# A change to a kernel

A Trainium2 kernel in raw Bass. Each change is traced through the code before it is run; then its result is given, and at the end why.

## The inputs

From the reference program:

~~~python
kernel_name = 'mk_macaron_d1_jaxref_r8_faab82'
_drawn_inputs = setup_inputs
def setup_inputs(seed: int=0):
    np.random.seed(seed)
    _w = jnp.asarray
    def _L0_attn_setup():
        import jax, jax.numpy as jnp
        import numpy as np
        B, S, D = (2, 256, 256)
        H, HD = (16, 128)
        NEG_INF = -1e+30
        def _rope_tables(seq_len, head_dim):
            freqs = 1.0 / 10000.0 ** (np.arange(0, head_dim, 2, dtype=np.float32) / head_dim)
            pos = np.arange(seq_len, dtype=np.float32)
            ang = np.outer(pos, freqs)
            return (jnp.asarray(np.cos(ang)), jnp.asarray(np.sin(ang)))
        def _apply_rope(x, cos, sin):
            x1 = x[..., 0::2]
            x2 = x[..., 1::2]
            rx1 = x1 * cos - x2 * sin
            rx2 = x1 * sin + x2 * cos
            return jnp.stack([rx1, rx2], axis=-1).reshape(x.shape)
        key = jax.random.key(seed)
        ks = jax.random.split(key, 5)
        scale = 1.0 / np.sqrt(D)
        return {'x': jax.random.normal(ks[0], (B, S, D), dtype=jnp.float32), 'Wq': jax.random.normal(ks[1], (D, H * HD), dtype=jnp.float32) * scale, 'Wk': jax.random.normal(ks[2], (D, H * HD), dtype=jnp.float32) * scale, 'Wv': jax.random.normal(ks[3], (D, H * HD), dtype=jnp.float32) * scale, 'Wo': jax.random.normal(ks[4], (H * HD, D), dtype=jnp.float32) * scale}
    _L0_attn_in = _L0_attn_setup()
    def _L0_ffn_setup():
        import jax, jax.numpy as jnp
        import numpy as np
        NUM_EXPERTS = 4
        key = jax.random.key(seed)
        k1, k2, k3 = jax.random.split(key, 3)
        B, N, H = (8, 256, 256)
        E = NUM_EXPERTS
        I = H * 4 // E
        x = jax.random.normal(k1, (B, N, H), dtype=jnp.float32)
        gate_up_proj = jax.random.normal(k2, (E, H, 2 * I), dtype=jnp.float32) * 0.02
        down_proj = jax.random.normal(k3, (E, I, H), dtype=jnp.float32) * 0.02
        return {'x': x, 'gate_up_proj': gate_up_proj, 'down_proj': down_proj}
    _L0_ffn_in = _L0_ffn_setup()
    _d = {'L0_attn_x': _L0_attn_in['x'], 'L0_attn_Wq': _L0_attn_in['Wq'], 'L0_attn_Wk': _L0_attn_in['Wk'], 'L0_attn_Wv': _L0_attn_in['Wv'], 'L0_attn_Wo': _L0_attn_in['Wo'], 'L0_ffn_gate_up_proj': _L0_ffn_in['gate_up_proj'], 'L0_ffn_down_proj': _L0_ffn_in['down_proj']}
    _x0 = _d['L0_attn_x']
    _d['L0_attn_x'] = jax.random.normal(jax.random.fold_in(jax.random.key(seed), 1), (4, 1024, 256), dtype=_x0.dtype)
    del _x0
    return _d
def setup_inputs(seed=0):
    import zlib
    import numpy as np
    out = dict(_drawn_inputs(seed))
    spreads = {}
    factors = {'L0_ffn_gate_up_proj': 3.498, 'L0_ffn_down_proj': 3.497}
    for name, (base, spread) in spreads.items():
        noise = np.random.default_rng([zlib.crc32(name.encode()), seed]).standard_normal(out[name].shape)
        drawn = base * np.exp(spread * noise) if base else spread * noise
        out[name] = jnp.asarray(drawn.astype(out[name].dtype))
    for name, factor in factors.items():
        out[name] = (out[name] * factor).astype(out[name].dtype)
    return out
~~~

## The kernel

This version passes the check below. Parts that the changes do not touch are left out, as marked.

~~~python
from contextlib import ExitStack
import concourse.bass as bass
import numpy as np
from concourse import mybir
ALU = mybir.AluOpType
ACT = mybir.ActivationFunctionType
AX = mybir.AxisListType
F32 = mybir.dt.float32
F32R = mybir.dt.float32r
P = 128
B, S, D = 4, 1024, 256
H, HD = 16, 128
E, I = 4, 256
EPS = 1e-5
NEG = -1e30
KT = D // P
CH = 512
NCH = S // CH
NT = S // P
PAIRS = H // 2
NPAIR = B * PAIRS
HALF = HD // 2
CTX_LO_DONE_CREDIT = 1
EXP_DONE_CREDIT = 3
INNER_DONE_CREDIT = 2
INNER_LO_CREDIT = 2
OUT_ADDED_CREDIT = 1
OUT_FILLED_CREDIT = 1
P_TURNED_CREDIT = 3
PT_LO_DONE_CREDIT = 2
STORED_CREDIT = 16
XNT_STORED_CREDIT = 32
Y_ADDED_CREDIT = 2
Y_DONE_CREDIT = 2
def passes(hi_a, lo_a, hi_b, lo_b):
    return (hi_a, hi_b), (hi_a, lo_b), (lo_a, hi_b)
def f(ap):
    return ap.bitcast(F32)
def ffn_stage(nc, tag, src, dst, gate_up, down, ident, xnt):
    post = xnt is not None
    with ExitStack() as ctx:
        def sb(name, shape, dt=F32):
            return ctx.enter_context(nc.sbuf_tensor(tag + name, shape, dt))
        def ps(name, shape):
            return ctx.enter_context(nc.psum_tensor(tag + name, shape, F32))
        def signal(name):
            return ctx.enter_context(nc.semaphore(tag + name))
# ... lines 48 to 59 left out
        xt_hi = sb("xt_hi", [P, KT, E, NCH, P], F32R)
        xt_lo = sb("xt_lo", [P, KT, E, NCH, P], F32R)
# ... lines 62 to 102 left out
        dve_own = signal("dve_own")
# ... lines 104 to 120 left out
            def batch(k, last):
                if not last:
                    sp.wait_ge(res_copied, k + 1)
                    sp.sem_inc(sp_own, 1)
                    sp.dma_start(x_in[:, :, :, :], src[k + 1].rearrange("(c p e) d -> p c e d", c=NCH, e=E)).then_inc(x_loaded, 16)
                sp.wait_ge(y_added, E * k + E + Y_ADDED_CREDIT)
                sp.sem_inc(sp_own, 1)
                sp.dma_start(dst[k].rearrange("(c p e) d -> p c e d", c=NCH, e=E), x_out[:, :, :, :]).then_inc(stored, 16)
                if post:
                    sp.wait_ge(turned_lo, groups * k + (8 if last else 12))
                    sp.sem_inc(sp_own, 1)
                    sp.dma_start(xnt[k, 0], f(xo_hi[:, :, :])).then_inc(xnt_stored, 16)
                    sp.dma_start(xnt[k, 1], f(xo_lo[:, :, :])).then_inc(xnt_stored, 16)
# ... lines 134 to 147 left out
            def batch(k, last):
                for e in range(E):
                    pool.wait_ge(inner_hi, E * k + e + 1)
                    pool.wait_ge(y_done, E * k + e - 1 + Y_DONE_CREDIT)
                    pool.tensor_tensor(in_lo[:, e % 2].rearrange("p a b -> p (a b)"), inner[:, e % 2],
                                       f(in_hi[:, e % 2].rearrange("p a b -> p (a b)")), ALU.subtract).then_inc(inner_lo, 1)
                    if e == 0 and not last:
                        root(norms * k + 1, 0)
                if post:
                    root(norms * k + (1 if last else 2), 1)
# ... lines 158 to 321 left out
            def batch(k, last):
                pe.wait_ge(turned_lo, groups * k + 4)
                gate_up_of(k, 0)
                gate_up_of(k, 1)
                down_of(k, 0)
                gate_up_of(k, 2)
                down_of(k, 1)
                gate_up_of(k, 3)
                down_of(k, 2)
                if not last:
                    turn_in(norms * k + 1, groups * k + 4)
                down_of(k, 3)
                if post:
                    turn_out(norms * k + (1 if last else 2), groups * k + (4 if last else 8))
# ... lines 336 to 341 left out
STEPS = 2 * NT
def chunks(s):
    h, i = divmod(s, NT)
    first = 12 * h + (i if i < 4 else 4 + 2 * (i - 4))
    return [(first + c, c, min(CH, P * (i + 1) - CH * c)) for c in range(i // 4 + 1)]
NCHUNK = sum(len(chunks(s)) for s in range(STEPS))
QKV_FILLS = {3 + n: f for n, f in enumerate([("q", 0), ("q", 1), ("q", 2), ("q", 3), ("k", 0), ("k", 1), ("k", 2),
                                             ("k", 3), ("v", 0), ("v", 1), ("v", 2), ("v", 3)])}
OUT_FILLS = {0: 0, 1: 1, 4: 2, 5: 3, 8: 4, 9: 5, 12: 6, 13: 7}
FILLS = []
for _s in range(STEPS):
    if _s in QKV_FILLS:
        FILLS.append(QKV_FILLS[_s])
    if _s in OUT_FILLS:
        FILLS.append(("o", OUT_FILLS[_s]))
WEIGHTS = [(0, "q"), (3, "k"), (6, "o"), (7, "v")]
W_INDEX = {w: n for n, (_, w) in enumerate(WEIGHTS)}
RDEN_BEFORE = 1
W_BEFORE = 3
def bank(kind, idx, m):
    if isinstance(m, int) and m == 0:
        return idx % 2
    return FILLS.index((kind, idx)) % 2
def attention_stage(nc, src, dst, xnt, wq, wk, wv, wo, rope, mask, ident):
    with ExitStack() as ctx:
        def sb(name, shape, dt=F32):
            return ctx.enter_context(nc.sbuf_tensor(name, shape, dt))
        def ps(name, shape):
            return ctx.enter_context(nc.psum_tensor(name, shape, F32))
        def signal(name):
            return ctx.enter_context(nc.semaphore(name))
# ... lines 373 to 375 left out
        xt_hi = sb("xt_hi", [P, KT, S], F32R)
        xt_lo = sb("xt_lo", [P, KT, S], F32R)
        x = sb("x", [P, NT, D])
        cs = sb("cs", [P, 4, 2, 256])
        msk = sb("msk", [P, P])
# ... lines 381 to 384 left out
        qk_raw = sb("qk_raw", [P, 2, 2, S])
        qk_hi = sb("qk_hi", [P, 2, 2, S], F32R)
        qk_lo = sb("qk_lo", [P, 2, 2, S], F32R)
# ... lines 388 to 395 left out
        part_max = sb("part_max", [P, 2, 4])
        neg_max = sb("neg_max", [P, 4])
# ... lines 398 to 400 left out
        ps_s = ps("ps_s", [P, 3, CH])
        ps_t = ps("ps_t", [P, 2, CH])
        ps_c = ps("ps_c", [P, CH])
        ps_f = ps("ps_f", [P, 2, CH])
        const_in = signal("const_in")
        raw_in = {w: signal(f"raw_in_{w}") for w in "qkvo"}
        q_scaled = signal("q_scaled")
        w_hi_done = signal("w_hi_done")
        w_lo_done = signal("w_lo_done")
        xt_in = signal("xt_in")
        x_in = [signal(f"x_in{c}") for c in range(2)]
        x_out = [signal(f"x_out{c}") for c in range(2)]
        zeroed = signal("zeroed")
        qk_filled = signal("qk_filled")
        v_filled = signal("v_filled")
        out_filled = signal("out_filled")
        prod_done = signal("prod_done")
        rot_done = signal("rot_done")
        parted = signal("parted")
        shifted = [signal(f"shifted{g}") for g in range(4)]
        qk_hi_done = signal("qk_hi_done")
        qk_lo_done = signal("qk_lo_done")
# ... lines 423 to 425 left out
        scored = signal("scored")
        part_done = signal("part_done")
        max_done = signal("max_done")
        exp_done = signal("exp_done")
        p_turned = signal("p_turned")
# ... lines 431 to 439 left out
        dve_own = signal("dve_own")
        def batches(eng, body):
            with eng.Fori(0, B) as b:
                body(b * PAIRS, b, "first")
                with eng.Fori(1, PAIRS - 1) as p:
                    body(b * PAIRS + p, b, "middle")
                body(b * PAIRS + PAIRS - 1, b, "last")
        def weight_view(t, w):
            return t[:, :, :].rearrange("p k (two f) -> p k two f", two=2) if w in "qk" else t[:, :, :]
        def raw_view(w):
            return raw[w][:, :, :].rearrange("p k (f two) -> p k two f", two=2) if w in "qk" else raw[w][:, :, :]
        block = ctx.enter_context(nc.Block())
        @block.sync
        def _(sp):
            w_dram = {"q": wq, "k": wk, "v": wv}
            def load_raw(w, pair):
                if w == "o":
                    view = wo[bass.ds(pair * 2 * HD, 2 * HD), :].rearrange("(h p) d -> p h d", p=P)
                else:
                    view = w_dram[w][:, bass.ds(pair * 2 * HD, 2 * HD)].rearrange("(k p) n -> p k n", p=P)
                sp.dma_start(raw[w][:, :, :], view).then_inc(raw_in[w], 16)
            def load_xt(batch):
                sp.dma_start(f(xt_hi[:, :, :]), xnt[batch, 0]).then_inc(xt_in, 16)
                sp.dma_start(f(xt_lo[:, :, :]), xnt[batch, 1]).then_inc(xt_in, 16)
            def shift(m, g):
                sp.wait_ge(rot_done, 8 * m + 2 * g + 2)
                sp.sem_inc(sp_own, 1)
                kind, cols = g // 2, slice(CH * (g % 2), CH * (g % 2) + CH)
                sp.dma_start(qk_raw[HALF:P, kind, 1, cols], qk_raw[HALF:P, kind, 0, cols]).then_inc(parted, 16)
                sp.dma_start(qk_raw[0:HALF, kind, 1, cols], rot2[HALF:P, g % 2]).then_inc(shifted[g], 16)
                sp.wait_ge(parted, 16 * (4 * m + g + 1))
                sp.sem_inc(sp_own, 1)
                sp.dma_start(qk_raw[HALF:P, kind, 0, cols], rot2[0:HALF, g % 2]).then_inc(shifted[g], 16)
            def rows(t, b, c):
                return t[b].rearrange("(t p) d -> p t d", p=P)[:, 4 * c:4 * c + 4]
            def turn_over_x(n, b, c, store):
                sp.wait_ge(out_added, 8 * n + 2 * c + 2 + OUT_ADDED_CREDIT)
                sp.sem_inc(sp_own, 1)
                if store:
                    sp.dma_start(rows(dst, b - 1, c), x[:, 4 * c:4 * c + 4]).then_inc(x_out[c], 16)
                    sp.wait_ge(x_out[c], 16 * b)
                    sp.sem_inc(sp_own, 1)
                sp.dma_start(x[:, 4 * c:4 * c + 4], rows(src, b, c)).then_inc(x_in[c], 16)
            def body(n, b, p, kind, store=True):
                def next_raw(w, at):
                    sp.wait_ge(w_lo_done, W_BEFORE + 4 * n + W_INDEX[w] + 1)
                    sp.sem_inc(sp_own, 1)
                    load_raw(w, (p + at) % PAIRS)
                if kind == "last":
                    sp.wait_ge(v_filled, 4 * n + 4)
                    sp.sem_inc(sp_own, 1)
                    load_xt((b + 1) % B)
                next_raw("q", 2)
                if kind == "first":
                    turn_over_x(n, b, 0, store)
                next_raw("k", 2)
                shift(n + 1, 0)
                if kind == "first":
                    turn_over_x(n, b, 1, store)
                shift(n + 1, 1)
                next_raw("o", 1)
                next_raw("v", 2)
                shift(n + 1, 2)
                shift(n + 1, 3)
            def batch(b, store):
                body(b * PAIRS, b, 0, "first", store)
                with sp.Fori(1, PAIRS - 1) as p:
                    body(b * PAIRS + p, b, p, "middle")
                body(b * PAIRS + PAIRS - 1, b, PAIRS - 1, "last")
# ... lines 509 to 511 left out
            sp.dma_start(cs[:, :, :, :], rope).then_inc(const_in, 16)
            sp.dma_start(msk[:, :], mask).then_inc(const_in, 16)
            sp.dma_start(idn[:, :], ident).then_inc(const_in, 16)
            load_raw("o", 0)
            for n, w in enumerate("qkv"):
                sp.wait_ge(w_lo_done, n + 1)
                load_raw(w, 1)
            for g in range(4):
                shift(0, g)
            batch(0, False)
            with sp.Fori(1, B) as b:
                batch(b, True)
            for c in range(2):
                sp.wait_ge(out_added, 8 * NPAIR + 2 * c + 2 + OUT_ADDED_CREDIT)
                sp.dma_start(rows(dst, B - 1, c), x[:, 4 * c:4 * c + 4]).then_inc(x_out[c], 16)
            for c in range(2):
                sp.wait_ge(x_out[c], 16 * B)
            for w in "qkvo":
                sp.wait_ge(raw_in[w], 16 * (NPAIR + (1 if w == "o" else 2)))
        @block.gpsimd
        def _(pool):
            def weight_lo(w, count, used, n_used):
                pool.wait_ge(w_hi_done, count)
                if used is not None:
                    pool.wait_ge(used, n_used)
                pool.tensor_tensor(weight_view(w_lo[w], w), raw_view(w), weight_view(f(w_hi[w][:, :, :]), w),
                                   ALU.subtract).then_inc(w_lo_done, 1)
            def rotate(m, idx):
                kind, t = divmod(idx, 4)
                g = idx // 2
                cols = slice(256 * t, 256 * t + 256)
                pool.wait_ge(prod_done, 8 * m + idx + 1)
                if idx % 2 == 0:
                    before = 32 * (m + 1) if g >= 2 else 32 * m
                    if not (isinstance(before, int) and before == 0):
                        pool.wait_ge(shifted[(g + 2) % 4], before)
                pool.tensor_tensor(qk_raw[:, kind, 0, cols], prod_a[:, idx % 2, 0], prod_a[:, idx % 2, 1], ALU.subtract)
                pool.tensor_tensor(rot2[:, g % 2, 256 * (t % 2):256 * (t % 2) + 256], prod_b[:, idx % 2, 0],
                                   prod_b[:, idx % 2, 1], ALU.add).then_inc(rot_done, 1)
            def qk_low(m, h, kind):
                pool.wait_ge(qk_hi_done, 4 * m + 2 * h + kind + 1)
                pool.tensor_tensor(qk_lo[:, kind, h], qk_raw[:, kind, h], f(qk_hi[:, kind, h]),
                                   ALU.subtract).then_inc(qk_lo_done, 1)
            def v_low(m, h):
                pool.wait_ge(v_hi_done, 2 * m + h + 1)
                cols = slice(HD * h, HD * h + HD)
                pool.tensor_tensor(v_lo[:, :, cols], v_raw[:, :, cols], f(v_hi[:, :, cols]),
                                   ALU.subtract).then_inc(v_lo_done, 1)
            def body(n, b, kind_of_body):
                for s in range(STEPS):
                    if s == 0:
                        qk_low(n, 1, 0)
                    if s == 1:
                        qk_low(n, 1, 1)
                    if s == 2:
                        v_low(n, 0)
                    if s == 3:
                        pool.wait_ge(qk_lo_done, 4 * n + 4)
                    if 3 <= s < 11:
                        rotate(n + 1, s - 3)
                    if s == 5:
                        v_low(n, 1)
                    if s in (12, 13):
                        qk_low(n + 1, 0, s - 12)
                    for idx, (step, w) in enumerate(WEIGHTS):
                        if step == s:
                            used, count = {"q": (qk_filled, 8 * n + 4), "k": (qk_filled, 8 * n + 8),
                                           "v": (v_filled, 4 * n + 4), "o": (out_filled, 8 * n + 4)}[w]
                            weight_lo(w, W_BEFORE + 4 * n + idx + 1, used, count)
            pool.memset(f(pt_hi[1][:, :, :]), 0.0).then_inc(zeroed, 1)
            pool.memset(f(v_lo[:, :, HD:]), 0.0).then_inc(zeroed, 1)
            for n, w in enumerate("qkv"):
                weight_lo(w, n + 1, None, 0)
            for idx in range(8):
                rotate(0, idx)
            for kind in range(2):
                qk_low(0, 0, kind)
            batches(pool, body)
        @block.scalar
        def _(act):
            def v_copy(m, idx):
                act.wait_ge(v_filled, 4 * m + idx + 1)
                act.activation(v_raw[:, 2 * idx:2 * idx + 2].rearrange("p t d -> p (t d)"), ps_f[:, bank("v", idx, m)],
                               ACT.Copy).then_inc(v_raw_done, 1)
            def qk_high(m, h, kind, n_scored):
                act.wait_ge(rot_done, 8 * m + 4 * kind + 4)
                for g in (2 * kind, 2 * kind + 1):
                    act.wait_ge(shifted[g], 32 * (m + 1))
                if n_scored is not None:
                    act.wait_ge(scored, n_scored)
                act.activation(qk_hi[:, kind, h], qk_raw[:, kind, h], ACT.Copy).then_inc(qk_hi_done, 1)
            def v_high(m, h, sig, n):
                act.wait_ge(v_raw_done, 4 * m + 4)
                act.wait_ge(sig, n)
                cols = slice(HD * h, HD * h + HD)
                act.activation(v_hi[:, :, cols], v_raw[:, :, cols], ACT.Copy).then_inc(v_hi_done, 1)
            def exps(n, s, slot_used=True):
                act.wait_ge(max_done, STEPS * n + s + 1)
                if slot_used:
                    before = chunks(s - 2)[-1][0] if s >= 2 else chunks(s - 2 + STEPS)[-1][0] - NCHUNK
                    act.wait_ge(p_turned, NCHUNK * n + before + 1 + P_TURNED_CREDIT)
                h, i = divmod(s, NT)
                for ci, c, k in chunks(s):
                    act.activation(probs[:, s % 2, CH * c:CH * c + k], ps_s[:, ci % 3, 0:k], ACT.Exp,
                                   bias=neg_max[:, s % 4:s % 4 + 1],
                                   accum_out=den[:, h, i, c:c + 1]).then_inc(exp_done, 1)
# ... lines 618 to 622 left out
            def ctx_high(n, k):
                act.wait_ge(pv_done, 4 * n + k + 1)
                act.wait_ge(out_filled, 8 * n + 2 * k + 2 + OUT_FILLED_CREDIT)
                act.activation(ctx_hi[:, :], ps_c[:, :], ACT.Copy).then_inc(ctx_hi_done, 1)
            def body(n, b, kind_of_body):
                for s in range(STEPS):
                    if s in QKV_FILLS and QKV_FILLS[s][0] == "v":
                        if QKV_FILLS[s][1] == 0:
                            act.wait_ge(v_lo_done, 2 * n + 2)
                        v_copy(n + 1, QKV_FILLS[s][1])
                    for ci, c, k in chunks(s):
                        pt_high(n, s, ci, c, k)
                    if s + 1 < STEPS:
                        exps(n, s + 1)
                    else:
                        exps(n + 1, 0)
                    if s % 4 == 3:
                        ctx_high(n, s // 4)
                    for step, w in WEIGHTS:
                        if step == s:
                            if w == "q":
                                act.wait_ge(q_scaled, n + 2)
                                act.wait_ge(qk_filled, 8 * n + 4)
                            else:
                                act.wait_ge(raw_in[w], 16 * n + (16 if w == "o" else 32))
                                used, count = {"k": (qk_filled, 8 * n + 8), "v": (v_filled, 4 * n + 4),
                                               "o": (out_filled, 8 * n + 4)}[w]
                                act.wait_ge(used, count)
                            act.activation(weight_view(w_hi[w], w), raw_view(w), ACT.Copy).then_inc(w_hi_done, 1)
                    if s in (0, 1):
                        qk_high(n, 1, s, NCHUNK * n + 1)
                    if s == 2:
                        v_high(n, 0, p_turned, NCHUNK * n + 1)
                    if s == 5:
                        v_high(n, 1, pv_done, 4 * n + 1)
                    if s in (12, 13):
                        qk_high(n + 1, 0, s - 12, NCHUNK * n + NCHUNK // 2)
            act.sem_inc(exp_done, EXP_DONE_CREDIT)
            for w in "qkv":
                if w == "q":
                    act.wait_ge(q_scaled, 1)
                else:
                    act.wait_ge(raw_in[w], 16)
                act.activation(weight_view(w_hi[w], w), raw_view(w), ACT.Copy).then_inc(w_hi_done, 1)
            for idx in range(4):
                v_copy(0, idx)
            for kind in range(2):
                qk_high(0, 0, kind, None)
            exps(0, 0, False)
            batches(act, body)
            for k in range(1):
                ctx_high(NPAIR, 0)
        @block.vector
        def _(dve):
            def scale_q(m):
                dve.wait_ge(raw_in["q"], 16 * (m + 1))
                dve.tensor_scalar(raw["q"][:, :, :], raw["q"][:, :, :], float(1.0 / np.sqrt(HD)), None,
                                  ALU.mult).then_inc(q_scaled, 1)
            def products(m, idx):
                kind, t = divmod(idx, 4)
                pair = ps_f[:, bank("qk"[kind], t, m)].rearrange("p (a n) -> p a n", a=2)
                dve.wait_ge(qk_filled, 8 * m + idx + 1)
                before = 8 * m + idx - 1
                if not (isinstance(before, int) and before <= 0):
                    dve.wait_ge(rot_done, before)
                dve.tensor_tensor(prod_a[:, idx % 2], pair, cs[:, t], ALU.mult)
                dve.tensor_tensor(prod_b[:, idx % 2], pair, cs[:, t, ::-1], ALU.mult).then_inc(prod_done, 1)
            parts = [0]
            for s in range(STEPS):
                i = s % NT
                parts.append(parts[-1] + (1 if i == 0 else 2 if i <= 4 else 3))
            def maxima(n, s):
                i = s % NT
                at = 0
                done = (0 if isinstance(n, int) and n == 0 else parts[STEPS] * n) + parts[s]
                for ci, c, k in chunks(s):
                    dve.wait_ge(scored, NCHUNK * n + ci + 1)
                    diagonal = c == i // 4
                    if diagonal:
                        dve.sem_inc(dve_own, 1)
                        own = ps_s[:, ci % 3, k - P:k]
                        dve.tensor_tensor_reduce(own, own, msk[:, :], 1.0, -3e38, ALU.add, ALU.max,
                                                 part_max[:, s % 2, at:at + 1]).then_inc(part_done, 1)
                        at += 1
                        k -= P
                    if k:
                        dve.tensor_reduce(part_max[:, s % 2, at:at + 1], ps_s[:, ci % 3, 0:k], AX.X, ALU.max)\
                           .then_inc(part_done, 1)
                        at += 1
                dve.wait_ge(part_done, done + at)
                dve.tensor_reduce(neg_max[:, s % 4:s % 4 + 1], part_max[:, s % 2, 0:at], AX.X, ALU.max,
                                  negate=True).then_inc(max_done, 1)
            def pt_low(n, s, ci, c, k):
                i = s % NT
                at = (slice(4 * c, 4 * c + k // P), slice(P * (i % 4), P * (i % 4) + P))
                dve.wait_ge(pt_hi_done, NCHUNK * n + ci + 1)
                dve.tensor_tensor(pt_lo[i // 4][:, at[0], at[1]], ps_t[:, ci % 2, 0:k].rearrange("p (j q) -> p j q", q=P),
                                  f(pt_hi[i // 4][:, at[0], at[1]]), ALU.subtract).then_inc(pt_lo_done, 1)
            def ctx_low(n, k):
                dve.wait_ge(ctx_hi_done, 4 * n + k + 1)
# ... lines 723 to 734 left out
            def add_out(n, w, kind):
                h = 1 if w < 4 else 0
                dve.wait_ge(out_filled, 8 * n + w + 1 + OUT_FILLED_CREDIT)
                for u in range(2):
                    t = 4 * (w // 2 % 2) + 2 * (w % 2) + u
                    last = dve.scalar_tensor_tensor(out=x[:, t], in0=ps_f[:, bank("o", w, n), D * u:D * u + D],
                                                    scalar=rden[:, h, t:t + 1], in1=x[:, t], op0=ALU.mult, op1=ALU.add)
                last.then_inc(out_added, 1)
            def body(n, b, kind_of_body):
                for s in range(STEPS):
                    if s == 0:
                        scale_q(n + 1)
                    if s in QKV_FILLS and QKV_FILLS[s][0] != "v":
                        kind, t = QKV_FILLS[s]
                        products(n + 1, 4 * "qk".index(kind) + t)
                    work = chunks(s)
                    pt_low(n, s, *work[0])
                    if s + 1 < STEPS:
                        maxima(n, s + 1)
                    else:
                        maxima(n + 1, 0)
                    if len(work) > 1:
                        pt_low(n, s, *work[1])
                    if s in OUT_FILLS:
# ... lines 759 to 776 left out
            dve.wait_ge(const_in, 48)
            for idx in range(8):
                products(0, idx)
            maxima(0, 0)
            batches(dve, body)
            add_out(NPAIR, 0, None)
            add_out(NPAIR, 1, None)
# ... lines 784 to 787 left out
        def _(pe):
            def bank_free(n, kind, idx):
                at = FILLS.index((kind, idx)) - 2
                before, j = FILLS[at]
                back = 1 if at < 0 else 0
                if before == "o":
                    pe.wait_ge(out_added, 8 * (n - back) + j + 1 + OUT_ADDED_CREDIT)
                elif before == "v":
                    pe.wait_ge(v_raw_done, 4 * (n + 1 - back) + j + 1)
                else:
                    pe.wait_ge(prod_done, 8 * (n + 1 - back) + 4 * "qk".index(before) + j + 1)
            def fill(m, kind, idx):
                out = ps_f[:, bank(kind, idx, m)]
                if kind == "v":
# ... lines 802 to 855 left out
            def body(n, b, kind_of_body):
                for s in range(STEPS):
                    h, i = divmod(s, NT)
                    m, nxt = (n, s + 1) if s + 1 < STEPS else (n + 1, 0)
                    if s == STEPS - 1:
                        pe.wait_ge(qk_lo_done, 4 * m + 2)
                    if s == NT - 1:
                        pe.wait_ge(qk_lo_done, 4 * n + 4)
                    scores(m, nxt, 0)
                    if s in QKV_FILLS:
                        kind, idx = QKV_FILLS[s]
                        if kind == "q" and idx == 0 and kind_of_body == "last":
                            pe.wait_ge(xt_in, 32 * b + 64)
                        if idx == 0:
                            pe.wait_ge(w_lo_done, W_BEFORE + 4 * n + W_INDEX[kind] + 1)
                        bank_free(n, kind, idx)
                        fill(n + 1, kind, idx)
                    if i == 0:
                        pe.wait_ge(ctx_lo_done, 4 * n + 2 * h + CTX_LO_DONE_CREDIT)
                        pe.wait_ge(pt_lo_done, NCHUNK * n + 12 * h + PT_LO_DONE_CREDIT)
                    if i == 4:
                        pe.wait_ge(ctx_lo_done, 4 * n + 2 * h + 1 + CTX_LO_DONE_CREDIT)
# ... lines 878 to 895 left out
                        turn(n, s, 1)
            pe.sem_inc(out_filled, OUT_FILLED_CREDIT)
            pe.sem_inc(p_turned, P_TURNED_CREDIT)
            pe.wait_ge(xt_in, 32)
            order = [(kind, idx) for kind in "qkv" for idx in range(4)]
            for at, (kind, idx) in enumerate(order):
                if idx == 0:
                    pe.wait_ge(w_lo_done, "qkv".index(kind) + 1)
                if at >= 2:
                    before, j = order[at - 2]
                    if before == "v":
                        pe.wait_ge(v_raw_done, j + 1)
                    else:
                        pe.wait_ge(prod_done, 4 * "qk".index(before) + j + 1)
                fill(0, kind, idx)
            pe.wait_ge(const_in, 48)
            pe.wait_ge(qk_lo_done, 2)
            scores(0, 0, 0)
            pe.wait_ge(v_raw_done, 4)
# ... lines 915 to 937 left out
_INS = ['L0_attn_x', 'L0_attn_Wq', 'L0_attn_Wk', 'L0_attn_Wv', 'L0_attn_Wo', 'L0_ffn_gate_up_proj', 'L0_ffn_down_proj']
def macaron(nc, x, wq, wk, wv, wo, gate_up, down, rope, mask, ident, out):
    x1 = nc.dram_tensor("x1", [B, S, D], F32).ap()
    x2 = nc.dram_tensor("x2", [B, S, D], F32).ap()
    xnt = nc.dram_tensor("xnt", [B, 2, P, KT * S], F32).ap().rearrange("b h p (k t) -> b h p k t", k=KT)
# ... lines 943 to 945 left out
def kernel(**inputs):
# ... lines 947 to 952 left out
    for name, value in [(name, inputs[name]) for name in _INS] + list(constants().items()):
        a = _np.ascontiguousarray(value)
        arrays[f"in_{name}_dram"] = a
        args.append(nc.dram_tensor(f"in_{name}_dram", a.shape, _mybir.dt.from_np(a.dtype), kind="ExternalInput").ap())
    args.append(nc.dram_tensor("out_0_dram", (B, S, D), F32, kind="ExternalOutput").ap())
# ... lines 958 to 961 left out
~~~

## The check

Each version is built for the chip and then run in the instruction-level simulator with its race detector on. The run must end, and the outputs must be finite and agree with the reference within bounds. A version can fail by a data race, a semaphore race, a deadlock, NaN or inf, wrong values, a read of memory that it has not written, or a refusal by the build. The simulator fills memory that was never written with NaN and refuses most reads of bytes that still belong to an earlier tile.

## Change 1, to the kernel above

~~~diff
--- before.py
+++ after.py
@@ -345,8 +345,9 @@
     first = 12 * h + (i if i < 4 else 4 + 2 * (i - 4))
     return [(first + c, c, min(CH, P * (i + 1) - CH * c)) for c in range(i // 4 + 1)]
 NCHUNK = sum(len(chunks(s)) for s in range(STEPS))
-QKV_FILLS = {3 + n: f for n, f in enumerate([("q", 0), ("q", 1), ("q", 2), ("q", 3), ("k", 0), ("k", 1), ("k", 2),
-                                             ("k", 3), ("v", 0), ("v", 1), ("v", 2), ("v", 3)])}
+QK_ORDER = [("q", 0), ("q", 1), ("k", 0), ("k", 1), ("q", 2), ("q", 3), ("k", 2), ("k", 3)]
+QKV_ORDER = QK_ORDER + [("v", 0), ("v", 1), ("v", 2), ("v", 3)]
+QKV_FILLS = dict(zip((2, 3, 4, 5, 6, 7, 10, 11, 12, 13, 14, 15), QKV_ORDER))
 OUT_FILLS = {0: 0, 1: 1, 4: 2, 5: 3, 8: 4, 9: 5, 12: 6, 13: 7}
 FILLS = []
 for _s in range(STEPS):
@@ -354,10 +355,14 @@
         FILLS.append(QKV_FILLS[_s])
     if _s in OUT_FILLS:
         FILLS.append(("o", OUT_FILLS[_s]))
-WEIGHTS = [(0, "q"), (3, "k"), (6, "o"), (7, "v")]
+WEIGHTS = [(1, "v"), (6, "o"), (8, "q"), (12, "k")]
 W_INDEX = {w: n for n, (_, w) in enumerate(WEIGHTS)}
+W_FIRST = ["q", "k", "v", "q", "k"]
+W_BEFORE = len(W_FIRST)
+QK_SPLITS = [(0, 0, 1, 0, 0), (1, 0, 1, 1, 0), (3, 0, 1, 0, 1), (6, 0, 1, 1, 1),
+             (8, 1, 0, 0, 0), (9, 1, 0, 1, 0), (13, 1, 0, 0, 1), (14, 1, 0, 1, 1)]
+QK_BEFORE = 4
 RDEN_BEFORE = 1
-W_BEFORE = 3
 def bank(kind, idx, m):
     if isinstance(m, int) and m == 0:
         return idx % 2
@@ -407,7 +412,7 @@
         q_scaled = signal("q_scaled")
         w_hi_done = signal("w_hi_done")
         w_lo_done = signal("w_lo_done")
-        xt_in = signal("xt_in")
+        xt_in = [signal(f"xt_in{half}") for half in range(2)]
         x_in = [signal(f"x_in{c}") for c in range(2)]
         x_out = [signal(f"x_out{c}") for c in range(2)]
         zeroed = signal("zeroed")
@@ -459,12 +464,14 @@
                     view = w_dram[w][:, bass.ds(pair * 2 * HD, 2 * HD)].rearrange("(k p) n -> p k n", p=P)
                 sp.dma_start(raw[w][:, :, :], view).then_inc(raw_in[w], 16)
             def load_xt(batch):
-                sp.dma_start(f(xt_hi[:, :, :]), xnt[batch, 0]).then_inc(xt_in, 16)
-                sp.dma_start(f(xt_lo[:, :, :]), xnt[batch, 1]).then_inc(xt_in, 16)
+                for half in range(2):
+                    toks = slice(CH * half, CH * half + CH)
+                    sp.dma_start(f(xt_hi[:, :, toks]), xnt[batch, 0][:, :, toks]).then_inc(xt_in[half], 16)
+                    sp.dma_start(f(xt_lo[:, :, toks]), xnt[batch, 1][:, :, toks]).then_inc(xt_in[half], 16)
             def shift(m, g):
                 sp.wait_ge(rot_done, 8 * m + 2 * g + 2)
                 sp.sem_inc(sp_own, 1)
-                kind, cols = g // 2, slice(CH * (g % 2), CH * (g % 2) + CH)
+                kind, cols = g % 2, slice(CH * (g // 2), CH * (g // 2) + CH)
                 sp.dma_start(qk_raw[HALF:P, kind, 1, cols], qk_raw[HALF:P, kind, 0, cols]).then_inc(parted, 16)
                 sp.dma_start(qk_raw[0:HALF, kind, 1, cols], rot2[HALF:P, g % 2]).then_inc(shifted[g], 16)
                 sp.wait_ge(parted, 16 * (4 * m + g + 1))
@@ -489,18 +496,18 @@
                     sp.wait_ge(v_filled, 4 * n + 4)
                     sp.sem_inc(sp_own, 1)
                     load_xt((b + 1) % B)
-                next_raw("q", 2)
+                next_raw("v", 2)
                 if kind == "first":
                     turn_over_x(n, b, 0, store)
-                next_raw("k", 2)
                 shift(n + 1, 0)
                 if kind == "first":
                     turn_over_x(n, b, 1, store)
                 shift(n + 1, 1)
                 next_raw("o", 1)
-                next_raw("v", 2)
                 shift(n + 1, 2)
+                next_raw("q", 3)
                 shift(n + 1, 3)
+                next_raw("k", 3)
             def batch(b, store):
                 body(b * PAIRS, b, 0, "first", store)
                 with sp.Fori(1, PAIRS - 1) as p:
@@ -513,9 +520,9 @@
             sp.dma_start(msk[:, :], mask).then_inc(const_in, 16)
             sp.dma_start(idn[:, :], ident).then_inc(const_in, 16)
             load_raw("o", 0)
-            for n, w in enumerate("qkv"):
+            for n, w in enumerate(W_FIRST):
                 sp.wait_ge(w_lo_done, n + 1)
-                load_raw(w, 1)
+                load_raw(w, 1 + n // 3)
             for g in range(4):
                 shift(0, g)
             batch(0, False)
@@ -527,7 +534,7 @@
             for c in range(2):
                 sp.wait_ge(x_out[c], 16 * B)
             for w in "qkvo":
-                sp.wait_ge(raw_in[w], 16 * (NPAIR + (1 if w == "o" else 2)))
+                sp.wait_ge(raw_in[w], 16 * (NPAIR + {"q": 3, "k": 3, "v": 2, "o": 1}[w]))
         @block.gpsimd
         def _(pool):
             def weight_lo(w, count, used, n_used):
@@ -537,10 +544,12 @@
                 pool.tensor_tensor(weight_view(w_lo[w], w), raw_view(w), weight_view(f(w_hi[w][:, :, :]), w),
                                    ALU.subtract).then_inc(w_lo_done, 1)
             def rotate(m, idx):
-                kind, t = divmod(idx, 4)
                 g = idx // 2
+                kind, t = "qk".index(QK_ORDER[idx][0]), QK_ORDER[idx][1]
                 cols = slice(256 * t, 256 * t + 256)
                 pool.wait_ge(prod_done, 8 * m + idx + 1)
+                if idx % 2 == 0 and not isinstance(m, int):
+                    pool.wait_ge(qk_lo_done, QK_BEFORE + 8 * (m - 1) + g + 1)
                 if idx % 2 == 0:
                     before = 32 * (m + 1) if g >= 2 else 32 * m
                     if not (isinstance(before, int) and before == 0):
@@ -548,9 +557,10 @@
                 pool.tensor_tensor(qk_raw[:, kind, 0, cols], prod_a[:, idx % 2, 0], prod_a[:, idx % 2, 1], ALU.subtract)
                 pool.tensor_tensor(rot2[:, g % 2, 256 * (t % 2):256 * (t % 2) + 256], prod_b[:, idx % 2, 0],
                                    prod_b[:, idx % 2, 1], ALU.add).then_inc(rot_done, 1)
-            def qk_low(m, h, kind):
-                pool.wait_ge(qk_hi_done, 4 * m + 2 * h + kind + 1)
-                pool.tensor_tensor(qk_lo[:, kind, h], qk_raw[:, kind, h], f(qk_hi[:, kind, h]),
+            def qk_low(count, h, kind, half):
+                toks = slice(CH * half, CH * half + CH)
+                pool.wait_ge(qk_hi_done, count)
+                pool.tensor_tensor(qk_lo[:, kind, h, toks], qk_raw[:, kind, h, toks], f(qk_hi[:, kind, h, toks]),
                                    ALU.subtract).then_inc(qk_lo_done, 1)
             def v_low(m, h):
                 pool.wait_ge(v_hi_done, 2 * m + h + 1)
@@ -559,33 +569,29 @@
                                    ALU.subtract).then_inc(v_lo_done, 1)
             def body(n, b, kind_of_body):
                 for s in range(STEPS):
-                    if s == 0:
-                        qk_low(n, 1, 0)
-                    if s == 1:
-                        qk_low(n, 1, 1)
+                    for j, (step, _, h, kind, half) in enumerate(QK_SPLITS):
+                        if step == s:
+                            qk_low(QK_BEFORE + 8 * n + j + 1, h, kind, half)
+                    if s in QKV_FILLS and QKV_FILLS[s][0] != "v":
+                        rotate(n + 1, QK_ORDER.index(QKV_FILLS[s]))
                     if s == 2:
                         v_low(n, 0)
-                    if s == 3:
-                        pool.wait_ge(qk_lo_done, 4 * n + 4)
-                    if 3 <= s < 11:
-                        rotate(n + 1, s - 3)
                     if s == 5:
                         v_low(n, 1)
-                    if s in (12, 13):
-                        qk_low(n + 1, 0, s - 12)
                     for idx, (step, w) in enumerate(WEIGHTS):
                         if step == s:
-                            used, count = {"q": (qk_filled, 8 * n + 4), "k": (qk_filled, 8 * n + 8),
-                                           "v": (v_filled, 4 * n + 4), "o": (out_filled, 8 * n + 4)}[w]
+                            used, count = {"v": (v_filled, 4 * n + 4), "o": (out_filled, 8 * n + 4 + OUT_FILLED_CREDIT),
+                                           "q": (qk_filled, 8 * n + 14), "k": (qk_filled, 8 * n + 16)}[w]
                             weight_lo(w, W_BEFORE + 4 * n + idx + 1, used, count)
             pool.memset(f(pt_hi[1][:, :, :]), 0.0).then_inc(zeroed, 1)
             pool.memset(f(v_lo[:, :, HD:]), 0.0).then_inc(zeroed, 1)
-            for n, w in enumerate("qkv"):
-                weight_lo(w, n + 1, None, 0)
-            for idx in range(8):
-                rotate(0, idx)
-            for kind in range(2):
-                qk_low(0, 0, kind)
+            for n, w in enumerate(W_FIRST):
+                if n == 3:
+                    for idx in range(8):
+                        rotate(0, idx)
+                    for j in range(4):
+                        qk_low(j + 1, 0, j % 2, j // 2)
+                weight_lo(w, n + 1, qk_filled if n >= 3 else None, 8)
             batches(pool, body)
         @block.scalar
         def _(act):
@@ -593,13 +599,14 @@
                 act.wait_ge(v_filled, 4 * m + idx + 1)
                 act.activation(v_raw[:, 2 * idx:2 * idx + 2].rearrange("p t d -> p (t d)"), ps_f[:, bank("v", idx, m)],
                                ACT.Copy).then_inc(v_raw_done, 1)
-            def qk_high(m, h, kind, n_scored):
-                act.wait_ge(rot_done, 8 * m + 4 * kind + 4)
-                for g in (2 * kind, 2 * kind + 1):
-                    act.wait_ge(shifted[g], 32 * (m + 1))
+            def qk_high(m, h, kind, half, n_scored):
+                g = 2 * half + kind
+                toks = slice(CH * half, CH * half + CH)
+                act.wait_ge(rot_done, 8 * m + 2 * g + 2)
+                act.wait_ge(shifted[g], 32 * (m + 1))
                 if n_scored is not None:
                     act.wait_ge(scored, n_scored)
-                act.activation(qk_hi[:, kind, h], qk_raw[:, kind, h], ACT.Copy).then_inc(qk_hi_done, 1)
+                act.activation(qk_hi[:, kind, h, toks], qk_raw[:, kind, h, toks], ACT.Copy).then_inc(qk_hi_done, 1)
             def v_high(m, h, sig, n):
                 act.wait_ge(v_raw_done, 4 * m + 4)
                 act.wait_ge(sig, n)
@@ -630,48 +637,48 @@
                         if QKV_FILLS[s][1] == 0:
                             act.wait_ge(v_lo_done, 2 * n + 2)
                         v_copy(n + 1, QKV_FILLS[s][1])
+                    m, nxt = (n, s + 1) if s + 1 < STEPS else (n + 1, 0)
+                    if len(chunks(nxt)) == 1:
+                        exps(m, nxt)
                     for ci, c, k in chunks(s):
                         pt_high(n, s, ci, c, k)
-                    if s + 1 < STEPS:
-                        exps(n, s + 1)
-                    else:
-                        exps(n + 1, 0)
+                    if len(chunks(nxt)) > 1:
+                        exps(m, nxt)
                     if s % 4 == 3:
                         ctx_high(n, s // 4)
                     for step, w in WEIGHTS:
                         if step == s:
                             if w == "q":
-                                act.wait_ge(q_scaled, n + 2)
-                                act.wait_ge(qk_filled, 8 * n + 4)
+                                act.wait_ge(q_scaled, n + 3)
                             else:
-                                act.wait_ge(raw_in[w], 16 * n + (16 if w == "o" else 32))
-                                used, count = {"k": (qk_filled, 8 * n + 8), "v": (v_filled, 4 * n + 4),
-                                               "o": (out_filled, 8 * n + 4)}[w]
-                                act.wait_ge(used, count)
+                                act.wait_ge(raw_in[w], 16 * n + {"v": 32, "o": 16, "k": 48}[w])
+                            used, count = {"v": (v_filled, 4 * n + 4), "o": (out_filled, 8 * n + 4 + OUT_FILLED_CREDIT),
+                                           "q": (qk_filled, 8 * n + 14), "k": (qk_filled, 8 * n + 16)}[w]
+                            act.wait_ge(used, count)
                             act.activation(weight_view(w_hi[w], w), raw_view(w), ACT.Copy).then_inc(w_hi_done, 1)
-                    if s in (0, 1):
-                        qk_high(n, 1, s, NCHUNK * n + 1)
+                    for step, ahead, h, kind, half in QK_SPLITS:
+                        if step == s:
+                            qk_high(n + ahead, h, kind, half, NCHUNK * n + (NCHUNK // 2 if ahead else 1))
                     if s == 2:
-                        v_high(n, 0, p_turned, NCHUNK * n + 1)
+                        v_high(n, 0, p_turned, NCHUNK * n + 1 + P_TURNED_CREDIT)
                     if s == 5:
                         v_high(n, 1, pv_done, 4 * n + 1)
-                    if s in (12, 13):
-                        qk_high(n + 1, 0, s - 12, NCHUNK * n + NCHUNK // 2)
             act.sem_inc(exp_done, EXP_DONE_CREDIT)
-            for w in "qkv":
+            for n, w in enumerate(W_FIRST):
+                if n == 3:
+                    for idx in range(4):
+                        v_copy(0, idx)
+                    for j in range(4):
+                        qk_high(0, 0, j % 2, j // 2, None)
+                    act.wait_ge(qk_filled, 8)
                 if w == "q":
-                    act.wait_ge(q_scaled, 1)
+                    act.wait_ge(q_scaled, 1 + n // 3)
                 else:
-                    act.wait_ge(raw_in[w], 16)
+                    act.wait_ge(raw_in[w], 16 + 16 * (n // 3))
                 act.activation(weight_view(w_hi[w], w), raw_view(w), ACT.Copy).then_inc(w_hi_done, 1)
-            for idx in range(4):
-                v_copy(0, idx)
-            for kind in range(2):
-                qk_high(0, 0, kind, None)
             exps(0, 0, False)
             batches(act, body)
-            for k in range(1):
-                ctx_high(NPAIR, 0)
+            ctx_high(NPAIR, 0)
         @block.vector
         def _(dve):
             def scale_q(m):
@@ -679,8 +686,8 @@
                 dve.tensor_scalar(raw["q"][:, :, :], raw["q"][:, :, :], float(1.0 / np.sqrt(HD)), None,
                                   ALU.mult).then_inc(q_scaled, 1)
             def products(m, idx):
-                kind, t = divmod(idx, 4)
-                pair = ps_f[:, bank("qk"[kind], t, m)].rearrange("p (a n) -> p a n", a=2)
+                kind, t = QK_ORDER[idx]
+                pair = ps_f[:, bank(kind, t, m)].rearrange("p (a n) -> p a n", a=2)
                 dve.wait_ge(qk_filled, 8 * m + idx + 1)
                 before = 8 * m + idx - 1
                 if not (isinstance(before, int) and before <= 0):
@@ -691,27 +698,26 @@
             for s in range(STEPS):
                 i = s % NT
                 parts.append(parts[-1] + (1 if i == 0 else 2 if i <= 4 else 3))
-            def maxima(n, s):
+            def part_maxima(n, s, which):
                 i = s % NT
-                at = 0
-                done = (0 if isinstance(n, int) and n == 0 else parts[STEPS] * n) + parts[s]
-                for ci, c, k in chunks(s):
-                    dve.wait_ge(scored, NCHUNK * n + ci + 1)
-                    diagonal = c == i // 4
-                    if diagonal:
-                        dve.sem_inc(dve_own, 1)
-                        own = ps_s[:, ci % 3, k - P:k]
-                        dve.tensor_tensor_reduce(own, own, msk[:, :], 1.0, -3e38, ALU.add, ALU.max,
-                                                 part_max[:, s % 2, at:at + 1]).then_inc(part_done, 1)
-                        at += 1
-                        k -= P
-                    if k:
-                        dve.tensor_reduce(part_max[:, s % 2, at:at + 1], ps_s[:, ci % 3, 0:k], AX.X, ALU.max)\
-                           .then_inc(part_done, 1)
-                        at += 1
-                dve.wait_ge(part_done, done + at)
-                dve.tensor_reduce(neg_max[:, s % 4:s % 4 + 1], part_max[:, s % 2, 0:at], AX.X, ALU.max,
-                                  negate=True).then_inc(max_done, 1)
+                ci, c, k = chunks(s)[which]
+                at = which
+                dve.wait_ge(scored, NCHUNK * n + ci + 1)
+                if c == i // 4:
+                    dve.sem_inc(dve_own, 1)
+                    own = ps_s[:, ci % 3, k - P:k]
+                    dve.tensor_tensor_reduce(own, own, msk[:, :], 1.0, -3e38, ALU.add, ALU.max,
+                                             part_max[:, s % 2, at:at + 1]).then_inc(part_done, 1)
+                    at += 1
+                    k -= P
+                if k:
+                    dve.tensor_reduce(part_max[:, s % 2, at:at + 1], ps_s[:, ci % 3, 0:k], AX.X, ALU.max)\
+                       .then_inc(part_done, 1)
+                    at += 1
+                if c == i // 4:
+                    dve.wait_ge(part_done, (parts[STEPS] * n if not isinstance(n, int) else 0) + parts[s] + at)
+                    dve.tensor_reduce(neg_max[:, s % 4:s % 4 + 1], part_max[:, s % 2, 0:at], AX.X, ALU.max,
+                                      negate=True).then_inc(max_done, 1)
             def pt_low(n, s, ci, c, k):
                 i = s % NT
                 at = (slice(4 * c, 4 * c + k // P), slice(P * (i % 4), P * (i % 4) + P))
@@ -742,17 +748,16 @@
                 last.then_inc(out_added, 1)
             def body(n, b, kind_of_body):
                 for s in range(STEPS):
-                    if s == 0:
-                        scale_q(n + 1)
+                    m, nxt = (n, s + 1) if s + 1 < STEPS else (n + 1, 0)
+                    if s == 7:
+                        scale_q(n + 2)
+                    part_maxima(m, nxt, 0)
                     if s in QKV_FILLS and QKV_FILLS[s][0] != "v":
-                        kind, t = QKV_FILLS[s]
-                        products(n + 1, 4 * "qk".index(kind) + t)
+                        products(n + 1, QK_ORDER.index(QKV_FILLS[s]))
                     work = chunks(s)
                     pt_low(n, s, *work[0])
-                    if s + 1 < STEPS:
-                        maxima(n, s + 1)
-                    else:
-                        maxima(n + 1, 0)
+                    if len(chunks(nxt)) > 1:
+                        part_maxima(m, nxt, 1)
                     if len(work) > 1:
                         pt_low(n, s, *work[1])
                     if s in OUT_FILLS:
@@ -777,7 +782,8 @@
             dve.wait_ge(const_in, 48)
             for idx in range(8):
                 products(0, idx)
-            maxima(0, 0)
+            scale_q(1)
+            part_maxima(0, 0, 0)
             batches(dve, body)
             add_out(NPAIR, 0, None)
             add_out(NPAIR, 1, None)
@@ -795,7 +801,7 @@
                 elif before == "v":
                     pe.wait_ge(v_raw_done, 4 * (n + 1 - back) + j + 1)
                 else:
-                    pe.wait_ge(prod_done, 8 * (n + 1 - back) + 4 * "qk".index(before) + j + 1)
+                    pe.wait_ge(prod_done, 8 * (n + 1 - back) + QK_ORDER.index((before, j)) + 1)
             def fill(m, kind, idx):
                 out = ps_f[:, bank(kind, idx, m)]
                 if kind == "v":
@@ -857,17 +863,19 @@
                 for s in range(STEPS):
                     h, i = divmod(s, NT)
                     m, nxt = (n, s + 1) if s + 1 < STEPS else (n + 1, 0)
+                    if s == 3:
+                        pe.wait_ge(qk_lo_done, QK_BEFORE + 8 * n)
+                    if s in (7, 11):
+                        pe.wait_ge(qk_lo_done, QK_BEFORE + 8 * n + (2 if s == 7 else 4))
                     if s == STEPS - 1:
-                        pe.wait_ge(qk_lo_done, 4 * m + 2)
-                    if s == NT - 1:
-                        pe.wait_ge(qk_lo_done, 4 * n + 4)
+                        pe.wait_ge(qk_lo_done, QK_BEFORE + 8 * n + 6)
                     scores(m, nxt, 0)
                     if s in QKV_FILLS:
                         kind, idx = QKV_FILLS[s]
-                        if kind == "q" and idx == 0 and kind_of_body == "last":
-                            pe.wait_ge(xt_in, 32 * b + 64)
+                        if kind == "q" and idx in (0, 2) and kind_of_body == "last":
+                            pe.wait_ge(xt_in[idx // 2], 32 * b + 64)
                         if idx == 0:
-                            pe.wait_ge(w_lo_done, W_BEFORE + 4 * n + W_INDEX[kind] + 1)
+                            pe.wait_ge(w_lo_done, {"q": 4 * n + 4, "k": 4 * n + 5, "v": W_BEFORE + 4 * n + 1}[kind])
                         bank_free(n, kind, idx)
                         fill(n + 1, kind, idx)
                     if i == 0:
@@ -896,8 +904,9 @@
                         turn(n, s, 1)
             pe.sem_inc(out_filled, OUT_FILLED_CREDIT)
             pe.sem_inc(p_turned, P_TURNED_CREDIT)
-            pe.wait_ge(xt_in, 32)
-            order = [(kind, idx) for kind in "qkv" for idx in range(4)]
+            for half in range(2):
+                pe.wait_ge(xt_in[half], 32)
+            order = QKV_ORDER
             for at, (kind, idx) in enumerate(order):
                 if idx == 0:
                     pe.wait_ge(w_lo_done, "qkv".index(kind) + 1)
@@ -906,7 +915,7 @@
                     if before == "v":
                         pe.wait_ge(v_raw_done, j + 1)
                     else:
-                        pe.wait_ge(prod_done, 4 * "qk".index(before) + j + 1)
+                        pe.wait_ge(prod_done, QK_ORDER.index((before, j)) + 1)
                 fill(0, kind, idx)
             pe.wait_ge(const_in, 48)
             pe.wait_ge(qk_lo_done, 2)
~~~

### Trace

1. Hunks in order.
 - Tables: fills become q0 q1 k0 k1 q2 q3 k2 k3 then v. `WEIGHTS` moves to v@1, o@6, q@8, k@12. `W_FIRST` has five entries, so `W_BEFORE` is 5. `QK_SPLITS` and `QK_BEFORE = 4` are new.
 - `xt_in`: one semaphore per token half.
 - SP: `load_xt` by halves; `shift` takes kind from `g % 2` and columns from `g // 2`; the `next_raw` order changes; the prologue loops over `W_FIRST`; final `raw_in` counts change.
 - Pool: `rotate` by `QK_ORDER` with an added `qk_lo_done` wait; `qk_low` by halves; the prologue interleaves rotates and splits with weight lows.
 - ACT: `qk_high` by halves; exps moved; weight waits changed; the prologue mirrors Pool.
 - DVE: `products` by `QK_ORDER`; `part_maxima` split; `scale_q` two ahead.
 - PE: `bank_free`, `qk_lo_done` counts, `xt_in` waits, prologue order.

2. PSUM `ps_f` bank order. The new `FILLS` is o0 o1 q0 q1 k0 o2 k1 o3 q2 q3 o4 o5 k2 k3 v0 o6 v1 o7 v2 v3, twenty entries, so parity holds from pair to pair. `bank_free` looks two back: k0 (index 4) waits for the product of q0, o4 (10) for that of q2, v0 (14) for that of k2, and o0 wraps to v2 with `back = 1`. For the qk fills the line `QK_ORDER.index((before, j)) + 1` gives the right count of `prod_done`. In the prologue `bank` gives `idx % 2` and the order is pairs, so position `at - 2` has the same bank. This closes.

3. Rotation buffers. Does group g use matching columns in `rotate`, `shift` and `qk_high`? For idx 0..7, g is 0,0,1,1,2,2,3,3 and covers q half 0, k half 0, q half 1, k half 1. `shift` has `kind = g % 2` and half `g // 2`; `qk_high` has `g = 2 * half + kind`. These agree. `rot2[:, g % 2]` is reused by g and g+2, and `shifted[(g + 2) % 4]` guards that. For a loop pair, overwriting `qk_raw` waits for `QK_BEFORE + 8 * (m - 1) + g + 1`; with m = 1 and g = 2 that is 7, which is the third of `QK_SPLITS` in the body of pair 0 (q, half 1, head 1). This is the last reader of those bytes, so the index is right.

4. `xt_in` halves. Each semaphore gets two DMAs of 16 per batch; the prologue waits for 32 on each, and the last pair of batch b waits for `32 * b + 64`. q0 and q1 need tokens 0..511, q2 and q3 the rest, and `idx in (0, 2)` picks the half. Only the full count is awaited, as the Trainium skill's page "DMA: Bandwidth & Descriptors" demands. k and v follow on PE in order after both waits.

5. SP prologue by hand. The deciding lines are:
 `for n, w in enumerate(W_FIRST): sp.wait_ge(w_lo_done, n + 1); load_raw(w, 1 + n // 3)`, followed by `for g in range(4): shift(0, g)`.
 With five entries SP waits for `w_lo_done` at 1, 2, 3, 4 and 5 before the first shift is issued. Before the change it waited only for 1, 2, 3. Question: can 4 and 5 be reached with no shift issued?

6. Pool prologue by hand. For n = 0, 1, 2 `weight_lo` runs for q, k and v with `used = None`, so `w_lo_done` reaches 3 once ACT has made the three high parts. At n = 3 the line `if n == 3:` runs first: `rotate(0, idx)` for 0..7, then four `qk_low`, and only then `weight_lo("q", 4, qk_filled, 8)`, which would make `w_lo_done` 4.
 - rotate(0,0): g = 0, `before = 32 * 0` is the integer 0, so no shifted wait. The new `qk_lo_done` wait is skipped as m is an int.
 - rotate(0,2): g = 1, `before` is 0 again, no wait.
 - rotate(0,4): g = 2, `before = 32 * (m + 1)` is 32, so `pool.wait_ge(shifted[0], 32)`.
 `rot_done` stands at 4 when Pool stops there.

7. Who raises `shifted[0]`? Both of its printed increments are the DMAs in `shift(m, g)`, on SP, with g = 0. The prologue call is `shift(0, 0)`, after the `W_FIRST` loop in SP's program order. SP stands at `sp.wait_ge(w_lo_done, 4)`. That fourth increment is on Pool after rotate(0,4), which needs `shifted[0] >= 32`. The circle is SP waits for Pool, Pool waits for SP.

8. Could another engine open the circle? `w_lo_done` is incremented in `weight_lo` on Pool only. ACT's fourth high weight also stands behind `qk_high(0, 0, 0, 0, None)`, which waits `shifted[0] >= 32`, so ACT stops in the same circle. DVE reaches products(0,6), which waits `rot_done >= 5`, and stops at 4. PE: k2 (at = 6) waits for the product of q2 and can fill, and k3 likewise after the product of q3; v0 then needs the product of k2, which DVE cannot start, so PE stops too. SP lines 509 to 511 are left out, but they precede the constants' loads; an increment of `shifted` there is not shown and the named credits include none for `shifted` or `w_lo_done`. Nothing printed breaks the circle.

9. Does anything fail before this point? The accesses up to then include the three weight splits, q and k fills, products and the first four rotates. raw q for pair 1 is loaded after `w_lo_done >= 1`, by which ACT's and Pool's reads of pair 0 have completed. prod slots are guarded: products(0,2) waits `rot_done` 1, and idx 3 waits 2. Each `rot_done` increment sits on the second of two Pool instructions; the Trainium skill's GPSIMD page says consecutive Pool instructions are not a barrier between the cores, but that pair of instructions is carried over and the semaphore itself joins the cores of the instruction it is on. ACT Copy and Pool operands are all in SBUF or, for v, PSUM read by ACT, which is legal. The sliced `xnt[batch, 0][:, :, toks]` has the same P, KT, 512 shape as its destination.

10. Remaining places, briefly. In the steady state SP places `next_raw("q", 3)` after shift 2 and `next_raw("k", 3)` after shift 3; Pool's q weight at step 8 follows rotate idx 5 at step 7, and rotate idx 6 at step 10 needs only `shifted[1]`, issued earlier. That order has no circle. Weight counts fit: body n's v is 5 + 4n + 1, and q for fill n+1 needs 4n + 4, met by prologue entry four at n = 0. `part_maxima` passes `at = which`, and a pair's count per step (1, 2, 3) matches `parts`. Parts of `scores`, `turn` and `pt_high` are left out, so the moved exps cannot be fully settled, and the run does not get that far.

11. Forecast. The first fault is in the attention prologue and holds on every schedule: SP at `w_lo_done >= 4`, Pool at `shifted[0] >= 32`, ACT at the same semaphore. The attention stage cannot end, so a deadlock is expected.

Verdict before the run: it deadlocks (chance of passing: 3 in 100).

### Result

The version deadlocked.

~~~text
DeadlockException: Deadlock detected!
simulate(): machine quiescent with 50 timeline(s) still parked — deadlock:
  core 0 I-1110: parked on SemWait { wait: SyncWait { sync_type: semaphore, id: 136, ant_name: Some("w_lo_done"), wait_mode: sem_ge_imm, wait_value: Some(4), wait_reg: None }, receive_overhead_ns: 0 }
  core 0 I-1738: parked on SemWait { wait: SyncWait { sync_type: semaphore, id: 150, ant_name: Some("shifted0"), wait_mode: sem_ge_imm, wait_value: Some(32), wait_reg: None }, receive_overhead_ns: 35 }
  core 0 I-2184: parked on SemWait { wait: SyncWait { sync_type: semaphore, id: 145, ant_name: Some("v_filled"), wait_mode: sem_ge_imm, wait_value: Some(1), wait_reg: None }, receive_overhead_ns: 8 }
  core 0 I-3290: parked on SemWait { wait: SyncWait { sync_type: semaphore, id: 148, ant_name: Some("rot_done"), wait_mode: sem_ge_imm, wait_value: Some(5), wait_reg: None }, receive_overhead_ns: 7 }
[cut]
~~~

## Trying a fix

Steps 5 to 7 found it: `w_lo_done` 4 is SP's wait and `shifted0` 32 is Pool's. `rot_done` 5 is DVE's; `v_filled` 1 is ACT's first `v_copy`, earlier than step 8 placed it. The list is cut. The repair must issue the shifts before the fourth weight wait.

~~~diff
--- before.py
+++ after.py
@@ -522,8 +522,9 @@
             load_raw("o", 0)
             for n, w in enumerate(W_FIRST):
+                if n == 3:
+                    for g in range(4):
+                        shift(0, g)
                 sp.wait_ge(w_lo_done, n + 1)
                 load_raw(w, 1 + n // 3)
-            for g in range(4):
-                shift(0, g)
             batch(0, False)
             with sp.Fori(1, B) as b:
~~~

SP now issues the four shifts at n = 3, where Pool and ACT place their rotates and splits. `shift(0, 0)` needs only `rot_done` 2, so `shifted[0]` reaches 32 and rotate 4 proceeds. The number and order of loads per `raw_in` semaphore stay as they were. The steady-state counts printed close on recount. The remaining risk is a second fault, likely in `scores`, `turn` or `pt_high`, which are left out, or a race that the deadlock hid. Chance of passing: 77 in 100.

The patched version passed the check.

The run confirms that the deadlock is gone in the simulator; the patched version was not run on a chip. The patch cures the fault by order alone and gives up nothing of the change: both early weight loads and their waits stay. The forecast's "needs only `rot_done` 2" is too narrow: the second DMA on `shifted[0]` also waits for `parted` 16, raised by the first DMA of the same call. The check called for no other edit.

## Why change 1 failed

The rule comes from code and message: a wait cannot be met by an increment that itself depends on an instruction standing behind that wait. Before the change the prologue loop ran over "qkv", and Pool made those three low parts before any rotate. A chip would likely hang too; the Trainium skill lists unsatisfiable semaphore waits among causes of hangs (not run).

The trace in hindsight. The trace's forecast was right, and steps 5 to 7 decided it.

Step 8 is false in "ACT stops in the same circle" through `qk_high`, and step 11 in "ACT at the same semaphore": four `v_copy(0, idx)` precede `qk_high`, and ACT is parked in the first.

Step 4, "after both waits": k0 and k1 fill at steps 4 and 5 of the body, before q2's wait at step 6.

Step 3, "the last reader of those bytes": `rotate` writes plane 0 of `qk_raw`; the seventh split reads plane 1.

Step 10 is too narrow in "needs only `shifted[1]`": `rotate(n + 1, 6)` also waits for `prod_done` and for `qk_lo_done` at 8 * n + 8. Step 10 left the moved exps open because of left-out lines. The patched version's pass settles that for the simulator alone.

To carry over. When waits are added or moved, walk each engine's program order and check that no increment a wait needs depends on an instruction behind that wait, here the `shift` DMAs behind SP's fourth `w_lo_done` wait.
